# Router stage: output-projection weight load issued earlier on its own semaphore, with the weight waits split per consumer

A Trainium2 kernel in raw Bass, reviewed for correctness before it was run.

## The reference

~~~python
import numpy as np
import jax
import jax.numpy as jnp
def _softmax(x, axis=-1):
    return jax.nn.softmax(x, axis=axis)
def _gelu(x):
    return jax.nn.gelu(x, approximate=True)
def _silu(x):
    return jax.nn.silu(x)
def _sigmoid(x):
    return jax.nn.sigmoid(x)
def _layernorm(x, axis=-1, eps=1e-05):
    m = jnp.mean(x, axis=axis, keepdims=True)
    v = jnp.var(x, axis=axis, keepdims=True)
    return (x - m) / jnp.sqrt(v + eps)
def _scatter_add(tgt, idx, src, axis=0):
    return tgt.at[idx].add(src)
def _segment_sum(src, seg, n):
    return jax.ops.segment_sum(src, seg, n)
kernel_name = 'mk_adj_ffn_d1_adj_r2_6c1e4a'
def setup_inputs(seed: int=0):
    np.random.seed(seed)
    _w = jnp.asarray
    def _rec_inputs():
        import jax
        import jax.numpy as jnp
        _gk = jax.random.key(seed)
        x = -0.0002928 + 1 * jax.random.normal(jax.random.fold_in(_gk, 1), (2048, 512), jnp.float32)
        _a = jax.random.bernoulli(jax.random.fold_in(_gk, 2), 0.000976562, (2048, 2048))
        _af = _a.astype(jnp.float32)
        adj = _af
        return (x, adj)
    x, adj = _rec_inputs()
    def _L0_gnn_setup():
        import jax, jax.numpy as jnp
        import numpy as np
        N = 2048
        D_IN = 512
        H = 16
        DH = D_IN // H
        ALPHA = 0.2
        MASK_VAL = -65500.0
        key = jax.random.key(seed)
        ks = jax.random.split(key, 7)
        x = jax.random.normal(ks[0], (N, D_IN), dtype=jnp.float32)
        adj = jax.random.randint(ks[1], (N, N), 0, 2).astype(jnp.float32)
        s = 1.0 / np.sqrt(D_IN)
        W_seq = jax.random.normal(ks[2], (D_IN, D_IN), dtype=jnp.float32) * s
        a1 = jax.random.normal(ks[3], (DH,), dtype=jnp.float32) / np.sqrt(DH)
        a2 = jax.random.normal(ks[4], (DH,), dtype=jnp.float32) / np.sqrt(DH)
        W_out = jax.random.normal(ks[5], (D_IN, D_IN), dtype=jnp.float32) * s
        b_out = jax.random.normal(ks[6], (D_IN,), dtype=jnp.float32) * 0.01
        return {'x': x, 'adj': adj, 'W_seq': W_seq, 'a1': a1, 'a2': a2, 'W_out': W_out, 'b_out': b_out}
    _L0_gnn_all = _L0_gnn_setup()
    _L0_gnn_in = {k: v for k, v in _L0_gnn_all.items() if k in ('W_seq', 'a1', 'a2', 'W_out', 'b_out')}
    del _L0_gnn_all
    def _L0_ffn_setup():
        import jax, jax.numpy as jnp
        import numpy as np
        import math
        B, S, D = (2, 1024, 512)
        H = 16
        HD = D // H
        FFN = 1024
        E = 8
        TOP_K = 2
        CAP_FACTOR = 1.25
        EPS = 1e-06
        BASE = 10000.0
        CAP = max(math.ceil(B * S * TOP_K * CAP_FACTOR / E), 1)
        def _rmsnorm(x, w):
            rms = jax.lax.rsqrt(jnp.mean(x * x, axis=-1, keepdims=True) + EPS)
            return w * x * rms
        def _rope(x, cos, sin):
            xr = x[..., 0::2]
            xi = x[..., 1::2]
            c = cos[None, None]
            s_ = sin[None, None]
            out_r = xr * c - xi * s_
            out_i = xr * s_ + xi * c
            return jnp.stack([out_r, out_i], axis=-1).reshape(x.shape)
        def _mha(x, w_qkv, w_o):
            b, s, d = x.shape
            qkv = x @ w_qkv
            q, k, v = jnp.split(qkv, 3, axis=-1)
            to_heads = lambda z: z.reshape(b, s, H, HD).transpose(0, 2, 1, 3)
            q, k, v = (to_heads(q), to_heads(k), to_heads(v))
            theta = BASE ** (-2.0 * (jnp.arange(HD // 2, dtype=jnp.float32) / HD))
            freqs = jnp.arange(s, dtype=jnp.float32)[:, None] * theta[None, :]
            cos, sin = (jnp.cos(freqs), jnp.sin(freqs))
            q = _rope(q, cos, sin)
            k = _rope(k, cos, sin)
            scores = jnp.einsum('bhqd,bhkd->bhqk', q, k) / jnp.sqrt(jnp.float32(HD))
            causal = jnp.tril(jnp.ones((s, s), dtype=bool))
            scores = jnp.where(causal, scores, -jnp.inf)
            attn = jax.nn.softmax(scores, axis=-1)
            y = jnp.einsum('bhqk,bhkd->bhqd', attn, v)
            y = y.transpose(0, 2, 1, 3).reshape(b, s, d)
            return y @ w_o
        def _moe(x, w_router, w1, w2):
            b, s, d = x.shape
            t = b * s
            xf = x.reshape(t, d)
            logits = xf.astype(jnp.float32) @ w_router.astype(jnp.float32)
            probs = jax.nn.softmax(logits, axis=-1)
            g, eidx = jax.lax.top_k(probs, TOP_K)
            fg = g.reshape(t * TOP_K)
            fe = eidx.reshape(t * TOP_K)
            tok_of = jnp.arange(t * TOP_K) // TOP_K
            masked = jnp.where(fe[None, :] == jnp.arange(E)[:, None], fg[None, :], -jnp.inf)
            vals, idx = jax.lax.top_k(masked, CAP)
            valid = jnp.isfinite(vals)
            gates = jnp.where(valid, vals, 0.0)
            tok = tok_of[idx]
            xe = xf[tok]
            h = jax.nn.relu(jnp.einsum('ecd,edf->ecf', xe, w1))
            ye = jnp.einsum('ecf,efd->ecd', h, w2) * gates[..., None]
            y = jnp.zeros_like(xf).at[tok.reshape(-1)].add(ye.reshape(-1, d))
            return y.reshape(b, s, d)
        key = jax.random.key(seed)
        ks = jax.random.split(key, 6)
        sd = 0.02
        return {'x': jax.random.normal(ks[0], (B, S, D), jnp.float32), 'g1': jnp.ones((D,), jnp.float32), 'w_qkv': jax.random.normal(ks[1], (D, 3 * D), jnp.float32) * sd, 'w_o': jax.random.normal(ks[2], (D, D), jnp.float32) * sd, 'g2': jnp.ones((D,), jnp.float32), 'w_router': jax.random.normal(ks[3], (D, E), jnp.float32) * sd, 'w1': jax.random.normal(ks[4], (E, D, FFN), jnp.float32) * sd, 'w2': jax.random.normal(ks[5], (E, FFN, D), jnp.float32) * sd}
    _L0_ffn_all = _L0_ffn_setup()
    _L0_ffn_in = {k: v for k, v in _L0_ffn_all.items() if k in ('g1', 'w_qkv', 'w_o', 'g2', 'w_router', 'w1', 'w2')}
    del _L0_ffn_all
    return {'x': x, 'adj': adj, 'L0_gnn_W_seq': _L0_gnn_in['W_seq'], 'L0_gnn_a1': _L0_gnn_in['a1'], 'L0_gnn_a2': _L0_gnn_in['a2'], 'L0_gnn_W_out': _L0_gnn_in['W_out'], 'L0_gnn_b_out': _L0_gnn_in['b_out'], 'L0_ffn_g1': _L0_ffn_in['g1'], 'L0_ffn_w_qkv': _L0_ffn_in['w_qkv'], 'L0_ffn_w_o': _L0_ffn_in['w_o'], 'L0_ffn_g2': _L0_ffn_in['g2'], 'L0_ffn_w_router': _L0_ffn_in['w_router'], 'L0_ffn_w1': _L0_ffn_in['w1'], 'L0_ffn_w2': _L0_ffn_in['w2']}
def reference(x, adj, L0_gnn_W_seq, L0_gnn_a1, L0_gnn_a2, L0_gnn_W_out, L0_gnn_b_out, L0_ffn_g1, L0_ffn_w_qkv, L0_ffn_w_o, L0_ffn_g2, L0_ffn_w_router, L0_ffn_w1, L0_ffn_w2):
    import jax
    import jax.numpy as jnp
    def _L0_gnn_ref(x, adj, W_seq, a1, a2, W_out, b_out):
        import jax, jax.numpy as jnp
        import numpy as np
        N = 2048
        D_IN = 512
        H = 16
        DH = D_IN // H
        ALPHA = 0.2
        MASK_VAL = -65500.0
        seq = (x @ W_seq).reshape(N, H, DH)
        score1 = jnp.einsum('nhd,d->hn', seq, a1)
        score2 = jnp.einsum('nhd,d->hn', seq, a2)
        scores = score1[:, :, None] + score2[:, None, :]
        scores = jax.nn.leaky_relu(scores, negative_slope=ALPHA)
        scores = scores + (1.0 - adj)[None, :, :] * MASK_VAL
        attn = jax.nn.softmax(scores, axis=-1)
        hidden = jnp.einsum('hij,jhd->ihd', attn, seq).reshape(N, D_IN)
        hidden = hidden @ W_out + b_out
        return jax.nn.elu(hidden)
    def _L0_ffn_ref(x, g1, w_qkv, w_o, g2, w_router, w1, w2):
        import jax, jax.numpy as jnp
        import numpy as np
        import math
        B, S, D = (2, 1024, 512)
        H = 16
        HD = D // H
        FFN = 1024
        E = 8
        TOP_K = 2
        CAP_FACTOR = 1.25
        EPS = 1e-06
        BASE = 10000.0
        CAP = max(math.ceil(B * S * TOP_K * CAP_FACTOR / E), 1)
        def _rmsnorm(x, w):
            rms = jax.lax.rsqrt(jnp.mean(x * x, axis=-1, keepdims=True) + EPS)
            return w * x * rms
        def _rope(x, cos, sin):
            xr = x[..., 0::2]
            xi = x[..., 1::2]
            c = cos[None, None]
            s_ = sin[None, None]
            out_r = xr * c - xi * s_
            out_i = xr * s_ + xi * c
            return jnp.stack([out_r, out_i], axis=-1).reshape(x.shape)
        def _mha(x, w_qkv, w_o):
            b, s, d = x.shape
            qkv = x @ w_qkv
            q, k, v = jnp.split(qkv, 3, axis=-1)
            to_heads = lambda z: z.reshape(b, s, H, HD).transpose(0, 2, 1, 3)
            q, k, v = (to_heads(q), to_heads(k), to_heads(v))
            theta = BASE ** (-2.0 * (jnp.arange(HD // 2, dtype=jnp.float32) / HD))
            freqs = jnp.arange(s, dtype=jnp.float32)[:, None] * theta[None, :]
            cos, sin = (jnp.cos(freqs), jnp.sin(freqs))
            q = _rope(q, cos, sin)
            k = _rope(k, cos, sin)
            scores = jnp.einsum('bhqd,bhkd->bhqk', q, k) / jnp.sqrt(jnp.float32(HD))
            causal = jnp.tril(jnp.ones((s, s), dtype=bool))
            scores = jnp.where(causal, scores, -jnp.inf)
            attn = jax.nn.softmax(scores, axis=-1)
            y = jnp.einsum('bhqk,bhkd->bhqd', attn, v)
            y = y.transpose(0, 2, 1, 3).reshape(b, s, d)
            return y @ w_o
        def _moe(x, w_router, w1, w2):
            b, s, d = x.shape
            t = b * s
            xf = x.reshape(t, d)
            logits = xf.astype(jnp.float32) @ w_router.astype(jnp.float32)
            probs = jax.nn.softmax(logits, axis=-1)
            g, eidx = jax.lax.top_k(probs, TOP_K)
            fg = g.reshape(t * TOP_K)
            fe = eidx.reshape(t * TOP_K)
            tok_of = jnp.arange(t * TOP_K) // TOP_K
            masked = jnp.where(fe[None, :] == jnp.arange(E)[:, None], fg[None, :], -jnp.inf)
            vals, idx = jax.lax.top_k(masked, CAP)
            valid = jnp.isfinite(vals)
            gates = jnp.where(valid, vals, 0.0)
            tok = tok_of[idx]
            xe = xf[tok]
            h = jax.nn.relu(jnp.einsum('ecd,edf->ecf', xe, w1))
            ye = jnp.einsum('ecf,efd->ecd', h, w2) * gates[..., None]
            y = jnp.zeros_like(xf).at[tok.reshape(-1)].add(ye.reshape(-1, d))
            return y.reshape(b, s, d)
        x = x + _mha(_rmsnorm(x, g1), w_qkv, w_o)
        x = x + _moe(_rmsnorm(x, g2), w_router, w1, w2)
        return x
    x = x + _L0_gnn_ref(_layernorm(x, axis=-1), adj, L0_gnn_W_seq, L0_gnn_a1, L0_gnn_a2, L0_gnn_W_out, L0_gnn_b_out)
    x = x + _L0_ffn_ref(_layernorm(x, axis=-1)[None], L0_ffn_g1, L0_ffn_w_qkv, L0_ffn_w_o, L0_ffn_g2, L0_ffn_w_router, L0_ffn_w1, L0_ffn_w2)[0]
    return x
_drawn_inputs = setup_inputs
def setup_inputs(seed=0):
    import zlib
    import numpy as np
    out = dict(_drawn_inputs(seed))
    spreads = {'L0_ffn_g1': (1.0, 0.6), 'L0_ffn_g2': (1.0, 0.6)}
    factors = {'L0_gnn_b_out': 7.286,
     'L0_ffn_w_qkv': 7.635,
     'L0_ffn_w_o': 7.404,
     'L0_ffn_w_router': 8.0,
     'L0_ffn_w1': 8.0,
     'L0_ffn_w2': 8.0}
    for name, (base, spread) in spreads.items():
        noise = np.random.default_rng([zlib.crc32(name.encode()), seed]).standard_normal(out[name].shape)
        drawn = base * np.exp(spread * noise) if base else spread * noise
        out[name] = jnp.asarray(drawn.astype(out[name].dtype))
    for name, factor in factors.items():
        out[name] = (out[name] * factor).astype(out[name].dtype)
    return out
~~~

## The kernel before

This version passed the check below.

Parts that the change does not touch are left out, as marked.

~~~python
from contextlib import ExitStack
import concourse.bass as bass
import numpy as np
from concourse import mybir
F32 = mybir.dt.float32
F32R = mybir.dt.float32r
BF16 = mybir.dt.bfloat16
I32 = mybir.dt.int32
U32 = mybir.dt.uint32
ALU = mybir.AluOpType
ACT = mybir.ActivationFunctionType
AX = mybir.AxisListType.X
ds = bass.ds
P = 128
N, D = 2048, 512
T = N // P
KD = D // P
H, DH = 16, 32
LN_EPS, RMS_EPS = 1e-5, 1e-6
ALPHA = 0.2
BANK = 512
class Stage:
# ... lines 23 to 29 left out
    def sb(self, name, shape, dt=F32):
        return self.ctx.enter_context(self.nc.sbuf_tensor(f"{self.name}_{name}", shape, dt))
    def ps(self, name, shape, dt=F32):
        return self.ctx.enter_context(self.nc.psum_tensor(f"{self.name}_{name}", shape, dt))
# ... lines 34 to 43 left out
def stage_sequence(nc, sem, keep, x, adj, w_seq, a1, a2):
    seq, adjT, s1, s2 = keep["seq"], keep["adjT"], keep["s1"], keep["s2"]
    with Stage(nc, "a") as st:
        X = keep["part"][:, :, :, :].rearrange("p t h c -> p (t h c)")[:, 0:T * D]
        X = X.rearrange("p (t d) -> p t d", t=T)
        xT = st.sb("xT", [P, KD, N])
        W = st.sb("w", [P, KD, D])
# ... lines 51 to 62 left out
        x_in = [sem(f"a_x_in{i}") for i in range(4)]
        w_in, a_in = sem("a_w_in"), sem("a_a_in")
        link, sd_ready, ve_ready = sem("a_link"), sem("a_sd_ready"), sem("a_ve_ready")
        stats_done, xn_ready, xT_full, xT_ready = (sem("a_" + n) for n in ("stats", "xn", "xTf", "xTr"))
# ... lines 67 to 74 left out
        with nc.Block() as block:
            @block.sync
            def _(sp):
                xv = x.rearrange("(t p) d -> p t d", p=P)
                for c in range(4):
                    sp.dma_start(X[:, 4 * c:4 * c + 4, :], xv[:, 4 * c:4 * c + 4, :]).then_inc(x_in[c], 16)
                sp.dma_start(W[:, :, :], w_seq.rearrange("(k p) n -> p k n", p=P)).then_inc(w_in, 16)
                for a, dst in ((a1, arow[0]), (a2, arow[1])):
                    sp.dma_start(dst[:, :], a.partition_broadcast(P)).then_inc(a_in, 16)
# ... lines 84 to 154 left out
            def _(pe):
                def product(t):
                    pe.wait_ge(xT_ready, t + 1)
                    if t == 0:
                        pe.wait_ge(w_in, 16)
                    if t >= 2:
                        pe.wait_ge(seq_ready, t - 1)
# ... lines 162 to 192 left out
def stage_factors(nc, sem, keep, s1_dram):
    s1, s2, ident = keep["s1"], keep["s2"], keep["ident"]
    fA, fB, fC, fD, ns2 = (keep[n] for n in ("A", "B", "C", "D", "ns2"))
    with Stage(nc, "f") as st:
# ... lines 197 to 200 left out
        M = st.sb("M", [P, H])
# ... lines 202 to 257 left out
def stage_adjacency_product(nc, sem, keep):
    seq, adjT, part, fD = keep["seq"], keep["adjT"], keep["part"], keep["D"]
    C = G4 * W1
    with Stage(nc, "g") as st:
        R = st.sb("R", [P, T, G4, W1])
        S = [st.sb(f"S{i}", [P, T, 3, C], BF16) for i in range(2)]
# ... lines 264 to 315 left out
HALF = N // 2
SLOTS = 8
SIGNS = 4
BY_ACT = tuple(j for j in range(T) if j % 5 != 2)
def stage_masks(nc, sem, keep, s1_dram):
    seq, adjT, part = keep["seq"], keep["adjT"], keep["part"]
    fA, fB, fC, fD, s2, ns2 = (keep[n] for n in ("A", "B", "C", "D", "s2", "ns2"))
    C = 2 * W1
    with Stage(nc, "m") as st:
        s1b = [st.sb(f"s1b{i}", [P, N]) for i in range(2)]
        R = [st.sb(f"R{i}", [P, T, C]) for i in range(2)]
        cols = [st.sb(f"cols{i}", [P, 4, T, 1]) for i in range(2)]
        S = [st.sb(f"S{i}", [P, T, 3, C], BF16) for i in range(2)]
        mask = [st.sb(f"mask{i}", [P, HALF], BF16) for i in range(SLOTS)]
        sign = [st.sb(f"sign{i}", [P, HALF], BF16) for i in range(SIGNS)]
        G = [st.sb(f"G{i}", [P, T // 2, C]) for i in range(2)]
        U = st.sb("U", [P, T // 2, W1])
        V = st.sb("V", [P, T // 2, W1])
# ... lines 334 to 348 left out
        UNITS = 4
        NA = len(BY_ACT)
# ... lines 351 to 523 left out
def stage_gnn_output(nc, sem, keep, x, w_out, b_out, g1, xe_dram):
    part, X1, xgT, mv, rstd, ident = (keep[n] for n in ("part", "X1", "xgT", "mv", "rstd", "ident"))
    with Stage(nc, "o") as st:
        W = st.sb("w", [P, KD, D])
        brow, grow = st.sb("brow", [P, D]), st.sb("grow", [P, D])
        Y = st.sb("y", [P, T, D])
# ... lines 530 to 541 left out
        x_in = [sem(f"o_x_in{i}") for i in range(4)]
        w_in, row_in = sem("o_w_in"), sem("o_row_in")
        link, hn_ready, hT_full, hT_ready, full, low_ready, exp_ready, x1_ready = (
            sem("o_" + n) for n in ("link", "hn", "hTf", "hTr", "full", "low", "exp", "x1"))
        ve_ready, sd_ready, y_ready, ms_ready, xg_ready, t_full, t_ready = (
            sem("o_" + n) for n in ("ve", "sd", "y", "ms", "xg", "tf", "tr"))
        with nc.Block() as block:
            @block.sync
            def _(sp):
                sp.dma_start(W[:, :, :], w_out.rearrange("(k p) n -> p k n", p=P)).then_inc(w_in, 16)
                sp.dma_start(brow[:, :], b_out.partition_broadcast(P)).then_inc(row_in, 16)
                sp.dma_start(grow[:, :], g1.partition_broadcast(P)).then_inc(row_in, 16)
# ... lines 554 to 635 left out
            def _(pe):
                def product(t):
                    pe.wait_ge(hT_ready, t + 1)
                    if t == 0:
                        pe.wait_ge(w_in, 16)
                    if t >= 2:
                        pe.wait_ge(low_ready, t - 1)
# ... lines 643 to 663 left out
EXPERTS, FFN, TOP, CAP = 8, 1024, 2, 640
ROWS = 3 * DH
NC = N // BANK
def stage_qkv(nc, sem, keep, w_qkv, cos, sin, parts_dram):
    xgT, V = keep["xgT"], keep["V"]
    with Stage(nc, "q") as st:
        W = st.sb("w", [P, KD, 3 * D])
        C, S = st.sb("cos", [P, N]), st.sb("sin", [P, N])
# ... lines 672 to 676 left out
        ps = [st.ps(f"p{i}", [P, BANK]) for i in range(4)]
        w_in = [sem(f"q_w_in{i}") for i in range(3)]
        t_in = sem("q_t_in")
        link, full, v_done, raw_ready, cos_done, parts_ready = (
# ... lines 681 to 683 left out
        with nc.Block() as block:
            @block.sync
            def _(sp):
                wv = w_qkv.rearrange("(k p) n -> p k n", p=P)
                for m in (2, 0, 1):
                    sp.dma_start(W[:, :, m * D:(m + 1) * D], wv[:, :, m * D:(m + 1) * D]).then_inc(w_in[m], 16)
                sp.dma_start(C[:, :], cos).then_inc(t_in, 16)
                sp.dma_start(S[:, :], sin).then_inc(t_in, 16)
# ... lines 692 to 699 left out
            def _(pe):
                pe.wait_ge(w_in[2], 16)
                for t in range(T):
                    if t >= 4:
# ... lines 704 to 708 left out
                for n, (m, g, c) in enumerate(jobs):
                    if n == 0:
                        pe.wait_ge(w_in[0], 16)
                        pe.wait_ge(w_in[1], 16)
                    if n < 4:
                        pe.wait_ge(v_done, T - 3 + n)
# ... lines 715 to 755 left out
def stage_attention(nc, sem, keep, parts_dram, o_dram):
    V, ident, ident_b = keep["V"], keep["ident"], keep["ident_b"]
    SCALE = float(DH) ** -0.5
    BIG = -1e30
    STEPS = []
# ... lines 761 to 763 left out
    NS = len(STEPS)
    END = {c: max(s for s in range(NS) if STEPS[s][0] == c) for c in range(NC)}
    PIECES = [(hh, t, ch, BANK if ch < t // 4 else (t % 4 + 1) * P)
              for hh in range(2) for t in range(T) for ch in range(t // 4 + 1)]
    NP = len(PIECES)
    FROM, TO = 3, 16
# ... lines 770 to 772 left out
    GAPS = 4
    K1 = ROWS + 1
    OUT = DH + 1
    with Stage(nc, "t") as st:
        Q = [[st.sb(f"Q{r}{hh}", [P, N], F32R) for hh in range(2)] for r in range(2)]
        K = [[st.sb(f"K{r}{hh}", [P, N], F32R) for hh in range(2)] for r in range(2)]
        v = [st.sb(f"v{r}", [P, T, 2, DH]) for r in range(2)]
        E = [[st.sb(f"E{s}{hh}", [P, 2, BANK]) for hh in range(2)] for s in range(2)]
# ... lines 781 to 799 left out
        LAST = H // 4 - 1
# ... lines 801 to 892 left out
                    hh, t, ch, w = PIECES[p]
                    dve.wait_ge(piece_full, j * (2 * NP) + r * NP + p + 1)
                    dve.tensor_reduce(rm[:, hh, t, ch:ch + 1], ps_m[p % 2][:, 0:w], AX, ALU.max).then_inc(piece_read, 1)
                def maxima(j, r, first=False):
                    dve.wait_ge(piece_read, j * (2 * NP) + r * NP + NP + 2)
                    lk(dve.tensor_reduce(m[:, :], rm[:, :, :, :].rearrange("p h t c -> p (h t) c"), AX, ALU.max))
                    lk(dve.tensor_scalar(m[:, :], m[:, :], -1.0, None, ALU.mult))
                    dve.sem_inc(m_ready, 1)
                    dve.wait_ge(mT_full, j * 2 + r + 1)
                    if not first:
                        dve.wait_ge(m_in[1 - r], (j * 32 + 32) if r else (j * 32))
                    lk(dve.tensor_copy(mT[:, :], ps_m[0][0:2 * T, 0:P]))
                    dve.sem_inc(mT_ready, 1)
                def main(j, r, following):
                    p = 0
                    for s, (c, kt, off, w) in enumerate(STEPS):
                        if following is not None:
                            for _ in range(share[s]):
                                piece(*following, p)
                                p += 1
                            if s == TO:
                                maxima(*following)
                        if s == END[c]:
                            copy(j, r, c)
                for p in range(NP):
                    piece(0, 0, p)
                maxima(0, 0, first=True)
                with dve.Fori(0, LAST) as j:
                    lk.restart()
                    main(j, 0, (j, 1))
                    main(j, 1, (j + 1, 0))
                lk.restart()
                main(LAST, 0, (LAST, 1))
                main(LAST, 1, None)
            @block.tensor
            def _(pe):
                pe.sem_inc(pv_done, 2)
                def piece(j, r, p):
                    hh, t, ch, w = PIECES[p]
                    if p == 0:
                        pe.wait_ge(stack_in[r], j * 192 + 192)
                    pe.wait_ge(piece_read, j * (2 * NP) + r * NP + p + 1)
                    diag = ch == t // 4
                    mm = pe.matmul(ps_m[p % 2][:, 0:w], Q[r][hh][0:ROWS, t * P:(t + 1) * P],
                                   K[r][hh][0:ROWS, ch * BANK:ch * BANK + w], start=True, stop=not diag)
                    if diag:
                        mm = pe.matmul(ps_m[p % 2][:, w - P:w], ident_b[:, :], triq[:, :], start=False, stop=True)
                    mm.then_inc(piece_full, 1)
                def maxima(j, r):
                    pe.wait_ge(m_ready, j * 2 + r + 1)
                    pe.transpose(ps_m[0][0:2 * T, 0:P], m[:, :], ident[:, :]).then_inc(mT_full, 1)
                def scores(j, r, s, hh):
                    c, kt, off, w = STEPS[s]
                    base = j * (2 * NS) + r * NS
                    if s == 0 and hh == 0:
                        pe.wait_ge(m_in[r], j * 32 + 32)
                    pe.wait_ge(exp_done[hh], base + s + 1)
                    q0 = c * BANK + off
                    diag = kt >= 4 * c
                    for b in range(2):
                        o = b * BANK
                        mm = pe.matmul(ps_s[hh][:, o:o + w], K[r][hh][0:K1, (kt + b) * P:(kt + b + 1) * P],
                                       Q[r][hh][0:K1, q0:q0 + w], start=True, stop=not diag)
                        if diag and b == 0:
                            mm = pe.matmul(ps_s[hh][:, o:o + P], ident_b[:, :], trik[:, P:2 * P], start=False, stop=True)
                        if diag and b == 1:
                            mm = pe.matmul(ps_s[hh][:, o:o + 2 * P], ident_b[:, :], trik[:, :], start=False, stop=True)
                    mm.then_inc(s_full[hh], 1)
                def values(j, r, s, b):
                    c, kt, off, w = STEPS[s]
                    base = j * (2 * NS) + r * NS
                    if s == 0:
                        pe.wait_ge(v_in[r], j + 1)
                    if kt + b == 0:
                        pe.wait_ge(o_copied, j * (2 * NC) + r * NC + c + 1)
                    for hh in range(2):
                        pe.wait_ge(exp_done[hh], base + s + 2)
                    for hh in range(2):
                        for z, lhs in enumerate((v[r][:, kt + b, hh, :], ones[:, :])):
                            g = 64 * hh + DH * z
                            mm = pe.matmul(ps_o[c % 2][g:g + DH, off:off + w], lhs, E[s % 2][hh][:, b, 0:w],
                                           start=(kt + b == 0), stop=(kt + b == 4 * c + 3))
                    if b == 1:
                        mm.then_inc(pv_done, 1)
                def main(j, r, following):
                    p = 0
                    for s in range(NS):
                        if s == NS - 1:
                            for hh in range(2):
                                pe.wait_ge(s_full[hh], j * (2 * NS) + r * NS + NS)
                            pe.sem_inc(stack_free[r], 1)
                        n = share[s] if following is not None else 0
                        for gap in range(GAPS):
                            if gap >= 2:
                                values(j, r, s, gap - 2)
                            elif s + 1 < NS:
                                scores(j, r, s + 1, gap)
                            elif following is not None:
                                scores(*following, 0, gap)
                            for _ in range((n + gap) // GAPS):
                                piece(*following, p)
                                p += 1
                        if following is not None and s == TO:
                            maxima(*following)
                    pe.wait_ge(pv_done, j * (2 * NS) + r * NS + NS + 2)
                    pe.sem_inc(v_free[r], 1)
                pe.wait_ge(setup, 10)
                for p in range(NP):
                    piece(0, 0, p)
                maxima(0, 0)
                for hh in range(2):
                    scores(0, 0, 0, hh)
                with pe.Fori(0, LAST) as j:
                    main(j, 0, (j, 1))
                    main(j, 1, (j + 1, 0))
                main(LAST, 0, (LAST, 1))
                main(LAST, 1, None)
def stage_router(nc, sem, keep, w_o, g2, w_router, o_dram, rec_dram, res_dram):
    X1, Z, mv, rstd, prob, ident = (keep[n] for n in ("X1", "Z", "mv", "rstd", "prob", "ident"))
    with Stage(nc, "r") as st:
        W, Wr = st.sb("w", [P, KD, D]), st.sb("wr", [P, KD, EXPERTS])
        oT = st.sb("oT", [P, KD, N])
        share = st.sb("share", [P, H * N // P])
        by = [st.sb(f"by{c}", [P, KD, BANK]) for c in range(2)]
        grow = st.sb("grow", [P, D])
        y0 = [st.sb(f"y0{i}", [P, D]) for i in range(2)]
        square = st.sb("square", [P, D])
        zT = [st.sb(f"zT{i}", [P, KD, P]) for i in range(2)]
        ms, ve, sd, rms = (st.sb(n, [P, T]) for n in ("ms", "ve", "sd", "rms"))
        lg = st.sb("lg", [P, T, EXPERTS])
        top, total = st.sb("top", [P, T, 1]), st.sb("total", [P, T, 1])
        ps = [st.ps(f"p{i}", [P, BANK]) for i in range(4)]
        ps_t = [st.ps(f"t{i}", [P, BANK]) for i in range(2)]
        ps_l = st.ps("l", [P, BANK])
        o_in = [sem(f"r_o_in{c}") for c in range(NC)]
        by_in = [sem(f"r_by_in{c}") for c in range(2)]
        den_in, share_ready, share_out, o_ready = (sem("r_" + n) for n in ("den_in", "share", "share_out", "o_ready"))
        w_in, link, full, y_ready, ms_ready, ve_ready, sd_ready, z_ready, zT_full, zT_ready = (
            sem("r_" + n) for n in ("w_in", "link", "full", "y", "ms", "ve", "sd", "z", "zTf", "zTr"))
        lg_full, res_ready, res_out, shifted, exp_done = (sem("r_" + n) for n in ("lg", "res", "res_out", "shift", "exp"))
        with nc.Block() as block:
            @block.sync
            def _(sp):
                ov = o_dram.rearrange("(h d) n -> h d n", d=DH + 1)
                sp.dma_start(share[:, :], ov[:, DH, :].rearrange("h (b q) -> h b q", b=P // H)).then_inc(den_in, 16)
                ok = ov.rearrange("(k g) d n -> g d k n", k=KD)
                for c in range(NC):
                    for g in range(P // DH):
                        sp.dma_start(oT[g * DH:(g + 1) * DH, :, c * BANK:(c + 1) * BANK],
                                     ok[g, 0:DH, :, c * BANK:(c + 1) * BANK]).then_inc(o_in[c], 16)
                sp.dma_start(W[:, :, :], w_o.rearrange("(k p) n -> p k n", p=P)).then_inc(w_in, 16)
                sp.dma_start(grow[:, :], g2.partition_broadcast(P)).then_inc(w_in, 16)
                sp.dma_start(Wr[:, :, :], w_router.rearrange("(k p) n -> p k n", p=P)).then_inc(w_in, 16)
                for c in range(4):
                    sp.wait_ge(res_ready, 4 * c + 4)
                    sp.dma_start(res_dram.rearrange("(t p) d -> p t d", p=P)[:, 4 * c:4 * c + 4, :],
                                 X1[:, 4 * c:4 * c + 4, :]).then_inc(res_out, 16)
                sp.wait_ge(res_out, 64)
            @block.gpsimd
            def _(pool):
                for t in range(T):
                    pool.wait_ge(y_ready, t + 1)
                    pool.tensor_tensor(X1[:, t, :], X1[:, t, :], Z[:, t, :], ALU.add).then_inc(res_ready, 1)
            @block.tensor
            def _(pe):
                pe.wait_ge(w_in, 48)
                for t in range(T):
                    if t % 4 == 0:
                        pe.wait_ge(o_ready, t // 4 + 1)
                    if t >= 4:
                        pe.wait_ge(y_ready, t - 3)
                    for k in range(KD):
                        mm = pe.matmul(ps[t % 4][:, :], oT[:, k, t * P:(t + 1) * P], W[:, k, :],
                                       start=(k == 0), stop=(k == KD - 1))
                    mm.then_inc(full, 1)
                def logits(t):
                    pe.wait_ge(zT_ready, t + 1)
                    for k in range(KD):
                        mm = pe.matmul(ps_l[:, t * EXPERTS:(t + 1) * EXPERTS], zT[t % 2][:, k, :], Wr[:, k, :],
                                       start=(k == 0), stop=(k == KD - 1))
                    mm.then_inc(lg_full, 1)
                for t in range(T):
                    pe.wait_ge(z_ready, t + 1)
                    if t >= 2:
                        pe.wait_ge(zT_ready, t - 1)
                    for k in range(KD):
                        mm = pe.transpose(ps_t[t % 2][:, k * P:(k + 1) * P], Z[:, t, k * P:(k + 1) * P], ident[:, :])
                    mm.then_inc(zT_full, 1)
                    if t >= 1:
                        logits(t - 1)
                logits(T - 1)
            @block.scalar
            def _(act):
                act.wait_ge(share_ready, 1)
                act.dma_start(rec_dram.rearrange("h (b q) -> (h b) q", b=P // H), share[:, :]).then_inc(share_out, 16)
                act.wait_ge(share_out, 16)
                rv = rec_dram.rearrange("(k g) n -> g k n", k=KD)
                def inverses(c):
                    for g in range(P // DH):
                        act.dma_start(by[c % 2][g * DH:(g + 1) * DH, :, :],
                                      rv[g, :, c * BANK:(c + 1) * BANK].partition_broadcast(DH)).then_inc(by_in[c % 2], 16)
                inverses(0)
                inverses(1)
                for t in range(T):
                    act.wait_ge(y_ready, t + 1)
                    if t >= 1:
                        act.wait_ge(ms_ready, t)
                    act.activation(square[:, :], Z[:, t, :], ACT.Square, accum_out=ms[:, t:t + 1]).then_inc(ms_ready, 1)
                    if t in (0, 4):
                        act.wait_ge(o_ready, t // 4 + 1)
                        inverses(t // 4 + 2)
                act.wait_ge(ve_ready, 1)
                act.activation(sd[:, :], ve[:, :], ACT.Sqrt).then_inc(sd_ready, 1)
                for t in range(T):
                    act.wait_ge(zT_full, t + 1)
                    if t >= 2:
                        act.wait_ge(lg_full, t - 1)
                    act.activation(zT[t % 2][:, :, :], ps_t[t % 2][:, :].rearrange("p (k q) -> p k q", q=P),
                                   ACT.Copy).then_inc(zT_ready, 1)
                act.wait_ge(shifted, 1)
                act.activation(lg[:, :, :], lg[:, :, :], ACT.Exp).then_inc(exp_done, 1)
            @block.vector
            def _(dve):
                lk = Link(dve, link)
                dve.wait_ge(den_in, 16)
                dve.reciprocal(share[:, :], share[:, :]).then_inc(share_ready, 1)
                for t in range(T):
                    if t % 4 == 0:
                        c = t // 4
                        dve.wait_ge(o_in[c], 16 * (P // DH))
                        dve.wait_ge(by_in[c % 2], 16 * (P // DH) * (c // 2 + 1))
                        part = oT[:, :, c * BANK:(c + 1) * BANK]
                        dve.tensor_tensor(part, part, by[c % 2][:, :, :], ALU.mult).then_inc(o_ready, 1)
                    lk(dve.tensor_scalar(y0[t % 2][:, :], X1[:, t, :], mv[:, t, 0:1], rstd[:, t:t + 1],
                                         ALU.subtract, ALU.mult))
                    dve.wait_ge(full, t + 1)
                    dve.tensor_tensor(Z[:, t, :], y0[t % 2][:, :], ps[t % 4][:, :], ALU.add).then_inc(y_ready, 1)
                dve.wait_ge(ms_ready, T)
                lk(dve.tensor_scalar(ve[:, :], ms[:, :], 1.0 / D, RMS_EPS, ALU.mult, ALU.add))
                dve.sem_inc(ve_ready, 1)
                dve.wait_ge(sd_ready, 1)
                root_of_inverse(dve, lk, rms, sd, ve)
                dve.wait_ge(w_in, 48)
                for t in range(T):
                    dve.wait_ge(res_ready, t + 1)
                    dve.scalar_tensor_tensor(Z[:, t, :], Z[:, t, :], rms[:, t:t + 1], grow[:, :],
                                             ALU.mult, ALU.mult).then_inc(z_ready, 1)
                dve.wait_ge(lg_full, T)
                pl = ps_l[:, 0:T * EXPERTS].rearrange("p (t e) -> p t e", e=EXPERTS)
                lk(dve.tensor_reduce(top[:, :, :], pl, AX, ALU.max))
                lk(dve.tensor_tensor(lg[:, :, :], pl, top[:, :, :].to_broadcast([P, T, EXPERTS]), ALU.subtract))
                dve.sem_inc(shifted, 1)
                dve.wait_ge(exp_done, 1)
                lk(dve.tensor_reduce(total[:, :, :], lg[:, :, :], AX, ALU.add))
                lk(dve.reciprocal(total[:, :, :], total[:, :, :]))
                lk(dve.tensor_tensor(prob[:, :, :], lg[:, :, :], total[:, :, :].to_broadcast([P, T, EXPERTS]), ALU.mult))
FAR = 1 << 20
def stage_slots(nc, sem, keep, xe_dram):
    Z, prob, gate, place = (keep[n] for n in ("Z", "prob", "gate", "place"))
    E = EXPERTS
    with Stage(nc, "s") as st:
        above = st.sb("above", [P, T, E, E])
        equal = st.sb("equal", [P, T, E, E])
        lower = st.sb("lower", [P, E, E])
        rank, G, sel, over, tie, tmp, slot = (st.sb(n, [P, T, E]) for n in ("rank", "G", "sel", "over", "tie", "tmp", "slot"))
        keptb, hit = st.sb("keptb", [P, T, E], BF16), st.sb("hit", [P, T, E], BF16)
        thr, cand = st.sb("thr", [P, E], I32), st.sb("cand", [P, E], I32)
        more = st.sb("more", [P, E], I32)
        room = st.sb("room", [P, E])
        first = st.sb("first", [P, E])
        onesb, before = st.sb("onesb", [P, P], BF16), st.sb("before", [P, P], BF16)
        choice = st.sb("choice", [P, T, E])
        kept = st.sb("kept", [P, T])
        dest = st.sb("dest", [P, T])
        index = st.sb("index", [P, 2, T], U32)
        ps_c = st.ps("c", [P, BANK])
        ps_p = st.ps("p", [P, BANK])
        setup, link, hit_ready, counted, kept_ready, placed, index_ready, scattered = (
            sem("s_" + n) for n in ("setup", "link", "hit", "counted", "kept", "placed", "index", "scattered"))
        BITS = list(range(29, -1, -1))
        flat = lambda a: a[:, :, :].rearrange("p t e -> p (t e)")
        with nc.Block() as block:
            @block.gpsimd
            def _(pool):
                pool.memset(lower[:, :, :], 1.0).then_inc(setup, 1)
                pool.memset(onesb[:, :], 1.0).then_inc(setup, 1)
                pool.memset(before[:, :], 1.0).then_inc(setup, 1)
                for e in range(E):
                    pool.memset(first[:, e:e + 1], float(e * CAP)).then_inc(setup, 1)
                pool.wait_ge(setup, 3 + E)
                pool.affine_select(out=lower[:, :, :], in_=lower[:, :, :], compare_op=ALU.is_gt, fill=0.0,
                                   base=0, pattern=[[1, E], [-1, E]], channel_multiplier=0).then_inc(setup, 1)
                pool.affine_select(out=before[:, :], in_=before[:, :], compare_op=ALU.is_gt, fill=0.0,
                                   base=0, pattern=[[1, P]], channel_multiplier=-1).then_inc(setup, 1)
                for c in range(TOP):
                    pool.wait_ge(index_ready, c + 1)
                    for t in range(T):
                        pool.indirect_dma_start(out=xe_dram, out_offset=bass.IndirectOffsetOnAxis(ap=index[:, c, t:t + 1], axis=0),
                                                in_=Z[:, t, :], in_offset=None, bounds_check=E * CAP - 1,
                                                oob_is_err=False).then_inc(scattered, 16)
                pool.wait_ge(scattered, 16 * TOP * T)
            @block.vector
            def _(dve):
                lk = Link(dve, link)
                dve.wait_ge(setup, 5 + E)
                mine = prob[:, :, :, None].to_broadcast([P, T, E, E])
                other = prob[:, :, None, :].to_broadcast([P, T, E, E])
                dve.tensor_tensor(above[:, :, :, :], other, mine, ALU.is_gt)
                lk(dve.tensor_tensor(equal[:, :, :, :], other, mine, ALU.is_equal))
                lk(dve.tensor_tensor(equal[:, :, :, :], equal[:, :, :, :],
                                     lower[:, None, :, :].to_broadcast([P, T, E, E]), ALU.mult))
                lk(dve.tensor_tensor(above[:, :, :, :], above[:, :, :, :], equal[:, :, :, :], ALU.add))
                lk(dve.tensor_reduce(rank[:, :, :], above[:, :, :, :], AX, ALU.add))
                lk(dve.tensor_scalar(sel[:, :, :], rank[:, :, :], TOP - 0.5, None, ALU.is_lt))
                lk(dve.tensor_tensor(G[:, :, :], prob[:, :, :], sel[:, :, :], ALU.mult))
                lk(dve.memset(thr[:, :], 0))
                for n, bit in enumerate(BITS):
                    lk(dve.tensor_scalar(cand[:, :], thr[:, :], 1 << bit, None, ALU.bitwise_or))
                    dve.tensor_tensor(hit[:, :, :], G[:, :, :],
                                      cand[:, None, :].bitcast(F32).to_broadcast([P, T, E]), ALU.is_ge).then_inc(hit_ready, 1)
                    dve.wait_ge(counted, n + 1)
                    lk(dve.tensor_reduce(room[:, :], ps_c[:, 0:T * E].rearrange("p (t e) -> p e t", e=E), AX, ALU.add))
                    lk(dve.tensor_scalar(more[:, :], room[:, :], CAP - 0.5, None, ALU.is_gt))
                    lk(dve.copy_predicated(thr[:, :], more[:, :], cand[:, :]))
                line = thr[:, None, :].bitcast(F32).to_broadcast([P, T, E])
                dve.tensor_tensor(over[:, :, :], G[:, :, :], line, ALU.is_gt)
                dve.tensor_tensor(tie[:, :, :], G[:, :, :], line, ALU.is_equal)
                lk(dve.tensor_tensor(hit[:, :, :], G[:, :, :], line, ALU.is_gt))
                dve.sem_inc(hit_ready, 1)
                lk(dve.tensor_tensor(tie[:, :, :], tie[:, :, :], sel[:, :, :], ALU.mult))
                lk(dve.tensor_copy(keptb[:, :, :], tie[:, :, :]))
                dve.sem_inc(kept_ready, 1)
                dve.wait_ge(counted, len(BITS) + 1)
                lk(dve.tensor_reduce(room[:, :], ps_c[:, 0:T * E].rearrange("p (t e) -> p e t", e=E), AX, ALU.add))
                lk(dve.tensor_scalar(room[:, :], room[:, :], -1.0, float(CAP), ALU.mult, ALU.add))
                dve.wait_ge(placed, 1)
                lk(dve.tensor_tensor(tmp[:, :, :], ps_p[:, 0:T * E].rearrange("p (t e) -> p t e", e=E),
                                     room[:, None, :].to_broadcast([P, T, E]), ALU.is_lt))
                lk(dve.tensor_tensor(tie[:, :, :], tie[:, :, :], tmp[:, :, :], ALU.mult))
                lk(dve.tensor_tensor(over[:, :, :], over[:, :, :], tie[:, :, :], ALU.add))
                lk(dve.tensor_copy(keptb[:, :, :], over[:, :, :]))
                dve.sem_inc(kept_ready, 1)
                dve.wait_ge(placed, 2)
                lk(dve.tensor_tensor(slot[:, :, :], ps_p[:, 0:T * E].rearrange("p (t e) -> p t e", e=E),
                                     first[:, None, :].to_broadcast([P, T, E]), ALU.add))
                for c in range(TOP):
                    lk(dve.tensor_scalar(choice[:, :, :], rank[:, :, :], float(c), None, ALU.is_equal))
                    lk(dve.tensor_tensor(choice[:, :, :], choice[:, :, :], over[:, :, :], ALU.mult))
                    lk(dve.tensor_reduce(kept[:, :], choice[:, :, :], AX, ALU.add))
                    lk(dve.tensor_tensor(tmp[:, :, :], choice[:, :, :], prob[:, :, :], ALU.mult))
                    lk(dve.tensor_reduce(gate[:, c, :], tmp[:, :, :], AX, ALU.add))
                    lk(dve.tensor_tensor(tmp[:, :, :], choice[:, :, :], slot[:, :, :], ALU.mult))
                    lk(dve.tensor_reduce(dest[:, :], tmp[:, :, :], AX, ALU.add))
                    dve.tensor_copy(place[:, c, :], dest[:, :])
                    lk(dve.tensor_scalar(kept[:, :], kept[:, :], -float(FAR), float(FAR), ALU.mult, ALU.add))
                    lk(dve.tensor_tensor(dest[:, :], dest[:, :], kept[:, :], ALU.add))
                    lk(dve.tensor_copy(index[:, c, :], dest[:, :]))
                    dve.sem_inc(index_ready, 1)
            @block.tensor
            def _(pe):
                pe.wait_ge(setup, 5 + E)
                for n in range(len(BITS) + 1):
                    pe.wait_ge(hit_ready, n + 1)
                    pe.matmul(ps_c[:, 0:T * E], onesb[:, :], flat(hit), start=True, stop=True).then_inc(counted, 1)
                for n in range(2):
                    pe.wait_ge(kept_ready, n + 1)
                    pe.matmul(ps_p[:, 0:T * E], before[:, :], flat(keptb), start=True, stop=False)
                    for t in range(T - 1):
                        mm = pe.matmul(ps_p[:, (t + 1) * E:T * E].rearrange("p (t e) -> p t e", e=E), onesb[:, :],
                                       keptb[:, t:t + 1, :].to_broadcast([P, T - 1 - t, E]),
                                       start=False, stop=(t == T - 2))
                    mm.then_inc(placed, 1)
FK = FFN // P
ST = CAP // P
HC = CAP // 2
def stage_experts(nc, sem, keep, w1, w2, xe_dram, ye_dram):
    ident = keep["ident"]
    with Stage(nc, "e") as st:
# ... lines 1271 to 1287 left out
        PARTS = ((0, 0), (0, 1), (1, 0))
        HN = 2 * FK
# ... lines 1290 to 1447 left out
def stage_combine(nc, sem, keep, res_dram, ye_dram, out):
    gate, place = keep["gate"], keep["place"]
    R = 4
# ... lines 1451 to 1488 left out
def constants():
# ... lines 1490 to 1494 left out
    return {"cos": np.tile(cos, (4, 1)), "sin": np.tile(sin, (4, 1))}
def program(nc, ins, outs, scratch, upto=99):
    sems = {}
    ctx = ExitStack()
    with ctx:
        def sem(name):
            if name not in sems:
                sems[name] = nc.alloc_semaphore(name=name)
# ... lines 1503 to 1541 left out
SCRATCH = {"s1": ((2 * P, P), F32), "parts": ((4, D, N), F32), "o": ((H * (DH + 1), N), F32), "rec": ((H, N), F32), "res": ((N, D), F32),
           "xe": ((EXPERTS * CAP, D), F32), "ye": ((EXPERTS * CAP, D), F32)}
NAMES = ["x", "adj", "L0_gnn_W_seq", "L0_gnn_a1", "L0_gnn_a2", "L0_gnn_W_out", "L0_gnn_b_out", "L0_ffn_g1",
         "L0_ffn_w_qkv", "L0_ffn_w_o", "L0_ffn_g2", "L0_ffn_w_router", "L0_ffn_w1", "L0_ffn_w2"]
def kernel(**inputs):
# ... lines 1547 to 1551 left out
    ins = {n: nc.dram_tensor(f"in_{n}", a.shape, mybir.dt.from_np(a.dtype), kind="ExternalInput").ap()
           for n, a in arrays.items()}
    out = nc.dram_tensor("out", (N, D), F32, kind="ExternalOutput").ap()
    scratch = {n: nc.dram_tensor(f"scratch_{n}", shape, dt).ap() for n, (shape, dt) in SCRATCH.items()}
# ... lines 1556 to 1559 left out
~~~

## The change

The router stage loaded all three weights after the four attention-output chunks and made TensorE wait for all of them before its first matmul. The change issues the `W` load right after chunk 0 of `oT` and gives it its own semaphore, `wo_in`. The projection can then begin once chunk 0 and `W` are present. `grow` and `Wr` stay at the end of the queue on `w_in`, and their consumers wait for them where they are first used.

~~~diff
--- before.py
+++ after.py
@@ -1024,8 +1024,9 @@
         ps = [st.ps(f"p{i}", [P, BANK]) for i in range(4)]
         ps_t = [st.ps(f"t{i}", [P, BANK]) for i in range(2)]
         ps_l = st.ps("l", [P, BANK])
         o_in = [sem(f"r_o_in{c}") for c in range(NC)]
+        wo_in = sem("r_wo_in")
         by_in = [sem(f"r_by_in{c}") for c in range(2)]
         den_in, share_ready, share_out, o_ready = (sem("r_" + n) for n in ("den_in", "share", "share_out", "o_ready"))
         w_in, link, full, y_ready, ms_ready, ve_ready, sd_ready, z_ready, zT_full, zT_ready = (
             sem("r_" + n) for n in ("w_in", "link", "full", "y", "ms", "ve", "sd", "z", "zTf", "zTr"))
@@ -1036,12 +1037,13 @@
                 ov = o_dram.rearrange("(h d) n -> h d n", d=DH + 1)
                 sp.dma_start(share[:, :], ov[:, DH, :].rearrange("h (b q) -> h b q", b=P // H)).then_inc(den_in, 16)
                 ok = ov.rearrange("(k g) d n -> g d k n", k=KD)
                 for c in range(NC):
+                    if c == 1:
+                        sp.dma_start(W[:, :, :], w_o.rearrange("(k p) n -> p k n", p=P)).then_inc(wo_in, 16)
                     for g in range(P // DH):
                         sp.dma_start(oT[g * DH:(g + 1) * DH, :, c * BANK:(c + 1) * BANK],
                                      ok[g, 0:DH, :, c * BANK:(c + 1) * BANK]).then_inc(o_in[c], 16)
-                sp.dma_start(W[:, :, :], w_o.rearrange("(k p) n -> p k n", p=P)).then_inc(w_in, 16)
                 sp.dma_start(grow[:, :], g2.partition_broadcast(P)).then_inc(w_in, 16)
                 sp.dma_start(Wr[:, :, :], w_router.rearrange("(k p) n -> p k n", p=P)).then_inc(w_in, 16)
                 for c in range(4):
                     sp.wait_ge(res_ready, 4 * c + 4)
@@ -1054,9 +1056,9 @@
                     pool.wait_ge(y_ready, t + 1)
                     pool.tensor_tensor(X1[:, t, :], X1[:, t, :], Z[:, t, :], ALU.add).then_inc(res_ready, 1)
             @block.tensor
             def _(pe):
-                pe.wait_ge(w_in, 48)
+                pe.wait_ge(wo_in, 16)
                 for t in range(T):
                     if t % 4 == 0:
                         pe.wait_ge(o_ready, t // 4 + 1)
                     if t >= 4:
@@ -1065,8 +1067,10 @@
                         mm = pe.matmul(ps[t % 4][:, :], oT[:, k, t * P:(t + 1) * P], W[:, k, :],
                                        start=(k == 0), stop=(k == KD - 1))
                     mm.then_inc(full, 1)
                 def logits(t):
+                    if t == 0:
+                        pe.wait_ge(w_in, 32)
                     pe.wait_ge(zT_ready, t + 1)
                     for k in range(KD):
                         mm = pe.matmul(ps_l[:, t * EXPERTS:(t + 1) * EXPERTS], zT[t % 2][:, k, :], Wr[:, k, :],
                                        start=(k == 0), stop=(k == KD - 1))
@@ -1131,9 +1135,9 @@
                 lk(dve.tensor_scalar(ve[:, :], ms[:, :], 1.0 / D, RMS_EPS, ALU.mult, ALU.add))
                 dve.sem_inc(ve_ready, 1)
                 dve.wait_ge(sd_ready, 1)
                 root_of_inverse(dve, lk, rms, sd, ve)
-                dve.wait_ge(w_in, 48)
+                dve.wait_ge(w_in, 32)
                 for t in range(T):
                     dve.wait_ge(res_ready, t + 1)
                     dve.scalar_tensor_tensor(Z[:, t, :], Z[:, t, :], rms[:, t:t + 1], grow[:, :],
                                              ALU.mult, ALU.mult).then_inc(z_ready, 1)
~~~

## The check

The check is the build for the chip, then a run in the instruction-level simulator with its race detector on. The run must end, and the outputs must be finite and agree with the reference within bounds. The ways it can end:

A. it passes
B. a data race: two accesses to the same memory (SBUF, PSUM or DRAM) that nothing orders, a PSUM bank conflict among them
C. a semaphore race: a wait that different increments can meet, or an increment or clear that is not ordered with a wait and can change what the wait sees
D. deadlock or hang: instructions wait on each other for ever, whether the build finds the cycle, the simulator stops, or the run times out
E. NaN or inf turns up in an output or on the way
F. wrong values: finite, but they differ from the reference by more than the check allows
G. a read of memory that was never written or still holds another tile's data, or an access out of bounds
H. the build refuses the kernel: no space, an operand or instruction that the hardware rules do not allow, or a check of the builder such as low-precision accumulation
I. the chip stops the program with an error

## The review, before the run

**Counts on the changed semaphores.** `wo_in` receives one increment of 16, because `if c == 1` is true once in `for c in range(NC)` with NC = 4. TensorE waits `pe.wait_ge(wo_in, 16)`, the full count of a single DMA, so no partial completion can satisfy it.

`w_in` now receives 16 from `grow` and 16 from `Wr`, 32 in all. Both remaining waiters, VectorE before the `scalar_tensor_tensor` loop and TensorE in `logits`, ask for 32. That can only be met when both loads have fully landed. No wait for 48 remains in the stage; a leftover one would have hung. ScalarE and GpSimd never used `w_in`.

**`W`.** SP's DMA writes it and the projection matmuls read it, ordered by `wo_in`. SP had no wait ahead of this DMA before the change either, so reuse of the previous stage's SBUF is protected exactly as before.

**`Wr`.** Only `logits` reads it. The first call is `logits(0)`, made at t = 1 of the transpose loop, so `if t == 0: pe.wait_ge(w_in, 32)` precedes every read. TensorE runs in order, so later calls inherit the wait.

**`grow`.** VectorE reads it after its own wait for 32.

**`oT`, the place deserving least trust.** TensorE may now read chunk 0 while chunks 1 to 3 are still arriving. Each chunk goes from DMA through `o_in[c]` (64 = 4 × 16) to the in-place VectorE multiply, then `o_ready`, then `pe.wait_ge(o_ready, t // 4 + 1)`.

For t = 0..3 the matmuls read columns 0..511 of every k. Chunk 1 DMAs and the next multiply touch columns 512..1023. These strided regions interleave over k but share no byte. In the old version too, VectorE scales chunk c+1 only after its wait on `full` for TensorE's last matmuls on chunk c. The old `w_in` wait was not needed to order the `oT` DMAs.

**Deadlock.** SP issues every load before its first `res_ready` wait, so the weights depend on nothing downstream.
- VectorE at t = 0 needs `o_in[0]` and `by_in[0]`, then `full` ≥ 1, which needs `wo_in` and `o_ready` 1. VectorE signals the latter before waiting on `full`.
- At t = 8 it needs `by_in[0]` ≥ 128, from `inverses(2)`, issued after `y_ready` 1 and `o_ready` 1.
- At t = 12 it needs `inverses(3)`, issued after `y_ready` 5 and `o_ready` 2. There is no cycle.
- In the logits loop, `logits(0)` waits on `w_in`, but VectorE has passed the same wait before raising any `z_ready`.

**PSUM.** The stage uses 4 + 2 + 1 = 7 banks, unchanged. `ps[t % 4]` is rewritten after `y_ready` ≥ t - 3. `ps_t[t % 2]` is rewritten after `zT_ready` ≥ t - 1. `ps_l` is read only after `lg_full` = 16. Each logits group finishes before the next `start=True` in that bank, so clearing its written bits harms nothing.

**Other buffers.** `by[0]` and `by[1]` are refilled after `o_ready` 1 and 2. `zT[t % 2]` is refilled after `lg_full` ≥ t - 1. `Z` is scaled only after all of `ms_ready` and the matching `res_ready`. None of these relied on the old TensorE wait.

**End of stage.** Every moved load is waited for by an engine inside the block, so none is in flight when the stage's memory is released.

**Build.** One more semaphore, `r_wo_in`, is allocated. The Trainium skill's main guide gives 256 per NeuronCore. The visible stages suggest the total stays below that, though hidden stages prevent an exact count. No tile, shape or dtype changes.

**Numerics.** The operands and accumulation order are identical.

Chances: A 95%, B 1.5%, C 0.5%, D 1%, E 0.3%, F 0.5%, G 0.4%, H 0.6%, I 0.2%.

Forecast: A

## The result

The version passed the check.

## Which parts matter

Each of these was run through the same check:

- the change without its part at lines 1040 to 1040 (from `for g in range(P // DH):`) of the kernel before: deadlocked ("DeadlockException: Deadlock detected! / simulate(): machine quiescent with 21 timeline(s) still parked — deadlock: /   core 0 I-11109: parked on SemWait { wait: SyncWait { sync_type: semaphore, id: 122, ant_name: Some("r_res"), wait_mode: sem_ge_imm, wait_value: Some(4), wait_reg: None }, receive_overhead_ns: 0 }")
- the change without its part at lines 1043 to 1043 (from `sp.dma_start(W[:, :, :], w_o.rearrange("(k p) n -> p k n", p=P)).then_`) of the kernel before: failed with a data race ("RaceCondition: Single-core race (core 0) / WRITE(r_w) without proper synchronization with prior op WRITE(r_w) that updates r_wo_in to 16, but this WRITE only waited on r_wo_in >= 0 since its last clear or decrement (32 increments before that are not counted). Both are SDMA packets (numbered per (queue, engine) ring, over the whole run, in the order their producers registered them): prior is packets on HWDGE queue of SP (qSPDynamicHW) engines 0,1,2,3,4,5,6,7,8,9,10,11,12,13,14,15 (#297 on engine 0); current is packets on HWDGE queue of SP (qSPDynamicHW) e")
- the change without its part at lines 1058 to 1058 (from `pe.wait_ge(w_in, 48)`) of the kernel before: deadlocked ("DeadlockException: Deadlock detected! / simulate(): machine quiescent with 21 timeline(s) still parked — deadlock: /   core 0 I-11110: parked on SemWait { wait: SyncWait { sync_type: semaphore, id: 122, ant_name: Some("r_res"), wait_mode: sem_ge_imm, wait_value: Some(4), wait_reg: None }, receive_overhead_ns: 0 }")

## Why

The change splits one counted semaphore into two, so the increments on each and the totals that their waiters ask for had to change together.

**`W` on `wo_in`.** One DMA writes `W`: `sp.dma_start(W[:, :, :], w_o.rearrange("(k p) n -> p k n", p=P)).then_inc(wo_in, 16)`. It sits under `if c == 1`, which is true once in four trips. TensorE's first instruction in the stage is `pe.wait_ge(wo_in, 16)`, the full count of that DMA.

Three runs pin this part down:

- Without the new DMA, nothing increments `wo_in`. In code order, SP issues all its loads and then reaches `sp.wait_ge(res_ready, 4 * c + 4)`, which is 4 at c = 0. The tool reports that wait, on `r_res` with value 4. `res_ready` comes from GpSimd after `y_ready`, `y_ready` from VectorE after `full`, and `full` from TensorE. By the counts TensorE holds all of them at `wo_in`; the printed message names only the SP wait.
- With the old `W` load kept as well, `W` is written twice with no wait between. The detector reported "WRITE(r_w) without proper synchronization with prior op WRITE(r_w)". Both loads are on SP's queue, so sharing a queue did not order them. In that version `w_in` would also reach 48 against waits of 32; no message shown concerns that.
- With `pe.wait_ge(w_in, 48)` left on TensorE, only `grow` and `Wr` feed `w_in`, so it stops at 32. SP again parks at `r_res` 4, behind TensorE by the same chain.

**`grow` and `Wr` on `w_in`.** Two DMAs share this semaphore, 16 each. Both waits ask for 32, the whole sum, so neither can pass on a mixture of partial completions. A wait of 16 for either load alone would be unsafe: the Trainium skill's page "DMA: Bandwidth & Descriptors" explains that in-flight DMAs sharing a semaphore can fill each other's count (not run). A leftover 48 on VectorE could never be met (not run).

**The wait in `logits`.** `if t == 0: pe.wait_ge(w_in, 32)` runs before the first read of `Wr`. It also repeats an order that already exists: VectorE passes its own `dve.wait_ge(w_in, 32)` before any `z_ready`, and TensorE waits for `z_ready` before its first transpose, ahead of `logits(0)`. Whether the check would accept the kernel without the `logits` wait is not run.

**`oT`.** TensorE may now start while later chunks are still loading. What orders each chunk is unchanged: four DMAs bring `o_in[c]` to 64, VectorE scales the chunk in place and raises `o_ready`, and TensorE waits `pe.wait_ge(o_ready, t // 4 + 1)`. The matmul at trip t reads columns `t * P:(t + 1) * P`, which lie inside chunk t // 4. Loads of other chunks touch other columns.

**Unchanged buffers.** `ps`, `ps_t`, `ps_l`, `by` and `zT` are reused or read behind `y_ready`, `zT_ready`, `lg_full` and `o_ready`. None of those waits changed.

**Not settled.** No run shown isolates the `logits` wait or VectorE's 48 to 32. The passing run shows that one more semaphore fits, not how many remain. Nothing shown says whether the earlier `W` load saves time.

## On a chip

Nothing shown was run on a chip, and nothing shown measures whether moving the `W` load forward makes the stage faster. The ordering itself rests on the code, since each weight wait asks for the full sum of increments on its semaphore and does not depend on the order in which the loads complete.

## The review in hindsight

The review called the pass correctly. The deciding step was the recount of both semaphores. It found 16 on `wo_in` from one DMA, 32 on `w_in` from two, and every waiter asking for the full sum. Its remark that no wait for 48 remains and "a leftover one would have hung" is borne out for TensorE by the run that kept `pe.wait_ge(w_in, 48)`.

It gave its least trust to `oT`. It closed that by the column ranges and by `o_ready`, rather than by assuming that the queue finishes in order. The run with two `W` loads shows the detector does not accept queue order between such loads.

It did not ask what would happen if the old `W` load had stayed beside the new one. Keeping both loads gave the only data race among the runs shown. The diff plainly removes the old line, so the omission did not affect the forecast.

## What to carry to other kernels

When one load is moved to its own semaphore, recount both semaphores and check every waiter on the old one. A wait left at the old total hangs, and a wait whose increment was dropped hangs too. Check also that the old load is gone, because two DMAs into the same bytes with nothing between them that waits for the first to complete are a race even when the same engine issues them on the same queue. When several DMAs that share a semaphore can be in flight at once, a wait for less than their full sum does not show which of them has landed.
